# A change to a kernel

A Trainium2 kernel in raw Bass. Each change is traced through the code before it is run; then its result is given, and at the end why.

## The kernel

This version passes the check below. Parts that the changes do not touch are left out, as marked.

~~~python
from contextlib import ExitStack
import numpy as np
import concourse.bass as bass
from concourse import mybir
F32 = mybir.dt.float32
BF16 = mybir.dt.bfloat16
F32R = mybir.dt.float32r
I32 = mybir.dt.int32
ALU = mybir.AluOpType
ACT = mybir.ActivationFunctionType
AX = mybir.AxisListType
P = 128
D = 256
KT = D // P
L = 1024
CH = 512
TT = CH // P
# ... lines 18 to 28 left out
def make_identities(nc, sem, identf, identb):
    identity_zero, identity_one = sem("identity_zero"), sem("identity_one")
    with nc.Block() as block:
        @block.gpsimd
        def _(pool):
# ... lines 34 to 40 left out
def ssm_phase(nc, sem, identf, x, x1, log_lam, lam_imag, b_real, b_imag, c_real, c_imag, d_skip, log_dt,
# ... lines 42 to 48 left out
    with ExitStack() as ctx:
        def sb(name, shape, dt=F32):
            return ctx.enter_context(nc.sbuf_tensor("ssm_" + name, shape, dt))
# ... lines 52 to 67 left out
        moments = [sb(f"moments{k}", [P, TT, 2]) for k in range(2)]
# ... lines 69 to 76 left out
        turned_ps = ctx.enter_context(nc.psum_tensor("ssm_turned", [P, KT, CH], F32))
        x_loaded = [sem(f"ssm_x_loaded{k}") for k in range(2)]
        y_stored = [sem(f"ssm_y_stored{k}") for k in range(2)]
# ... lines 80 to 83 left out
        def rstds(pool, n, k, old):
            pool.wait_ge(moments_done, n + 1)
            nc.gpsimd.tensor_tensor(var_eps[k][:, :], moments[k][:, :, 1], eps[:, :], ALU.add).then_inc(eps_added, 1)
            pool.wait_ge(eps_added, n + 1)
            if old:
                pool.wait_ge(xn_ready, n - 1)
            nc.gpsimd.tensor_tensor(rstd[k][:, :], var_eps[k][:, :], minus_half[:, :], ALU.pow).then_inc(rstd_ready, 1)
# ... lines 91 to 102 left out
        def scale(dve, n, k, old):
            dve.wait_ge(rstd_ready, n + 1)
            if old:
                dve.wait_ge(turned, KT * (n - 1))
# ... lines 107 to 110 left out
        def low(dve, n, k):
            for f in range(KT):
                dve.wait_ge(xnT_ready, KT * n + f + 1)
                nc.vector.tensor_tensor(xnT_lo[k][:, f, :], turned_ps[:, f, :], xnT[k][:, f, :],
                                        ALU.subtract).then_inc(xnT_lo_ready, 1)
        def evacuate(act, n, k, old):
            act.wait_ge(turned, KT * n + 1)
            if old:
                act.wait_ge(out_ready, n - 1)
            for f in range(KT):
                if f:
                    act.wait_ge(turned, KT * n + f + 1)
                nc.scalar.activation(xnT[k][:, f, :], turned_ps[:, f, :], ACT.Copy).then_inc(xnT_ready, 1)
        def turn(pe, n, k, first):
            pe.wait_ge(xn_ready, n + 1)
            if not first:
                pe.wait_ge(xnT_lo_ready, KT * n)
            for f in range(KT):
                for t in range(TT):
                    last = pe.transpose(turned_ps[:, f, t * P:(t + 1) * P], xn[k][:, t, f * P:(f + 1) * P],
                                        identf[:, :])
                last.then_inc(turned, 1)
        with ExitStack() as pre:
            def sbp(name, shape, dt=F32):
                return pre.enter_context(nc.sbuf_tensor("ssm_pre_" + name, shape, dt))
# ... lines 136 to 172 left out
            with nc.Block() as block:
                @block.sync
                def _(sp):
                    sp.dma_start(xt[0][:, :, :], xs[0]).then_inc(x_loaded[0], 16)
                    with nc.allow_non_contiguous_dma(reason="a few short columns, once"):
                        for dst, src in column_loads:
                            sp.dma_start(dst, src).then_inc(columns_loaded, 16)
                        for dst, src in loads:
                            sp.dma_start(dst, src).then_inc(loaded, 16)
                    sp.dma_start(xt[1][:, :, :], xs[1]).then_inc(x_loaded[1], 16)
                @block.gpsimd
                def _(pool):
                    step = Chain(pool, pool_step)
                    nc.gpsimd.memset(eps[:, :], EPS).then_inc(const_ready, 1)
                    nc.gpsimd.memset(minus_half[:, :], -0.5).then_inc(const_ready, 1)
# ... lines 188 to 198 left out
                    pool.wait_ge(const_ready, 2)
                    rstds(pool, 0, 0, False)
                @block.vector
                def _(dve):
# ... lines 203 to 231 left out
                    dve.wait_ge(loaded, 16 * len(loads))
# ... lines 233 to 247 left out
                    v.tensor_tensor(ang[:, :], ang[:, :], tmp[:, :], ALU.subtract).then_inc(angle_ready, 1)
# ... lines 249 to 262 left out
                    v.tensor_tensor(steps[:, :], steps[:, :], tmp[:, :], ALU.subtract).then_inc(cos_angle_ready, 1)
# ... lines 264 to 274 left out
                def _(act):
# ... lines 276 to 282 left out
                def _(pe):
                    pe.wait_ge(loaded, 16 * len(loads))
# ... lines 285 to 302 left out
        with nc.Block() as block:
            @block.sync
            def _(sp):
# ... lines 306 to 310 left out
                def store(n, k):
                    sp.wait_ge(y_ready, n + 1)
                    sp.dma_start(x1s[n], y[k][:, :, :]).then_inc(y_stored[k], 16)
# ... lines 314 to 320 left out
                for k in range(2):
                    sp.wait_ge(y_stored[k], 16 * 2)
                for dst, chunk, loaded in next_loads(x1s):
                    sp.dma_start(dst, chunk).then_inc(loaded, 16)
                for n in range(2 * (n_steps - 1) - 1, n_chunks):
                    store(n, n % 2)
                for k in range(2):
                    sp.wait_ge(y_stored[k], 16 * n_steps)
            @block.gpsimd
            def _(pool):
# ... lines 331 to 333 left out
                def residual_bias(n, it, k, old):
# ... lines 335 to 337 left out
                    nc.gpsimd.tensor_tensor(xb[k][:, :, :], xt[k][:, :, :],
                                            bias_row[:, :].unsqueeze(1).to_broadcast([P, TT, D]),
                                            ALU.add).then_inc(xb_ready, 1)
# ... lines 341 to 346 left out
            def _(dve):
                def scan(n, k, old):
# ... lines 349 to 353 left out
                    nc.vector.tensor_tensor(u[:, :], u_cos[:, :], u_sin[:, :], ALU.add).then_inc(u_ready, 1)
                    dve.wait_ge(u_ready, n + 1)
                    nc.vector.tensor_tensor_scan(w[k][:, :], decay[:, 0:1].to_broadcast([P, CH]), u[:, :],
                                                 w[1 - k][:, CH - 1:CH] if k else 0.0,
                                                 ALU.mult, ALU.add).then_inc(w_ready, 1)
# ... lines 359 to 363 left out
                def residual(n, it, k, old):
                    dve.wait_ge(out_ready, n + 1)
                    dve.wait_ge(xb_ready, n + 1)
                    if old:
                        dve.wait_ge(y_stored[k], 16 * it)
                    nc.vector.tensor_tensor(y[k][:, :, :], out_ps[:, :, :], xb[k][:, :, :],
                                            ALU.add).then_inc(y_ready, 1)
# ... lines 371 to 390 left out
            def _(act):
# ... lines 392 to 396 left out
            def _(pe):
# ... lines 398 to 425 left out
                def slot(n, k, first, old):
                    turn(pe, n + 1, 1 - k, False)
# ... lines 428 to 433 left out
                        slot(2 * it + k, k, False, True)
                slot(2 * (n_steps - 1), 0, False, True)
                out(2 * (n_steps - 1) + 1, 1, False)
# ... lines 437 to 443 stand in the diff
            [sem("ffn_" + n) for n in names])
def ffn_phase(nc, sem, shared, start, name, identf, x1, x2, cn, gc, adaptive_range, early=None):
    HALF, QUARTER = D // 2, D // 4
    CHAINS = 2 * NCH
    SLOTS = 3 * CHAINS
    PAIRS = SLOTS // 2
    n_steps = x1.shape[0] // 2
    end = start + n_steps
# ... lines 452 to 455 left out
    with ExitStack() as ctx:
        def sb(n, shape, dt=F32):
            return ctx.enter_context(nc.sbuf_tensor(name + n, shape, dt))
        def psum(n, shape):
            return ctx.enter_context(nc.psum_tensor(name + n, shape, F32))
        def sems(names):
            return [sem(name + n) for n in names.split()]
        w1, w2, w3 = sb("w1", [P, KT, D]), sb("w2", [P, KT, P]), sb("w3", [P, 64])
        w4 = sb("w4", [P, 2])
        g1w, g2w, g3w = sb("g1w", [P, KT, P]), sb("g2w", [P, 64]), sb("g3w", [64, P])
        g3col = sb("g3col", [64, 1])
        b1, b2, b3 = sb("b1", [P, KT]), sb("b2", [P, 1]), sb("b3", [P, 1])
# ... lines 468 to 474 left out
        carrier, base_carrier, base_ones = sb("carrier", [1, CHAINS]), sb("base_carrier", [1, CHAINS]), sb("base_ones", [1, 1])
        xt = early or [sb(f"x{c}", [P, TT, D]) for c in range(CHAINS)]
        z0 = [[sb(f"z{s}_{c}", [P, TT, D]) for s in range(3 if c == 0 else 2)] for c in range(CHAINS)]
        y = [sb(f"y{c}", [P, TT, D]) for c in range(CHAINS)]
        uv0_of_0 = [sb(f"uv0_0_{s}", [P, TT, 2 * D]) for s in range(2)]
        uv0_of = [None] + [sb(f"uv0_{c}", [P, TT, 2 * D]) for c in range(1, CHAINS)]
        uv1 = [sb(f"uv1_{c}", [P, TT, 2 * D]) for c in range(CHAINS)]
# ... lines 482 to 488 stand in the diff
        moments = [[sb(f"moments{s}_{c}", [P, TT, 2]) for s in range(3 if c == 0 else 2)] for c in range(CHAINS)]
        std = [[sb(f"std{s}_{c}", [P, TT]) for s in range(3 if c == 0 else 2)] for c in range(CHAINS)]
        var_eps = sb("var_eps", [P, TT])
        rstd = [sb(f"rstd{c}", [P, TT]) for c in range(CHAINS)]
        tanh_token = sb("tanh_token", [P, TT, 2])
        c_pos = [[sb(f"c_pos{i}_{j}", [P, TT, 2]) for j in range(2)] for i in range(3)]
        c_neg = [sb(f"c_neg{j}", [P, TT, 2]) for j in range(2)]
        a_two, b_two = [[sb(f"{n}{j}", [P, TT, 2]) for j in range(2)] for n in ("a_two", "b_two")]
        b_pos, b_neg = [[sb(f"{n}{j}", [P, TT, 2]) for j in range(2)] for n in ("b_pos", "b_neg")]
        a_std = [sb(f"a_std{j}", [P, TT, 2]) for j in range(2)]
        prod, prod_a, prod_b, a_three = [sb(n, [P, TT, 2]) for n in ("prod", "prod_a", "prod_b", "a_three")]
        sums = sb("sums", [P, CHAINS, KT])
        g1, g2 = sb("g1", [P, 2]), sb("g2", [64, 2])
        tanh_global = sb("tanh_global", [P, 2])
        kappa = sb("kappa", [P, 2, 2])
        zT_ps = psum("zTp", [P, CH])
        uv_ps = [psum(f"uvp{k}", [P, 2 * D]) for k in range(2)]
        turned_ps = psum("turned", [P, KT, CH])
        h2_ps, h3_ps, token_ps = psum("h2p", [P, 512]), psum("h3p", [P, 512]), psum("tp", [P, 512])
        global_ps = token_ps[:, 256:262]
# ... lines 509 to 519 stand in the diff
        def of_batch(sets, it, c):
            return sets[c][it % len(sets[c])]
        zT_at_start = [(zT_hi, zT_lo), (zT_hi_other, zT_lo_other)]
        banks_at_start = [(zT_ps[:, :], h2_ps[:, :]), (turned_ps[:, 0, :], turned_ps[:, 1, :])]
# ... lines 524 to 527 left out
        def steps(run):
            for it in range(start, end):
                run(it, it % 2, it == start, it >= end - 2, it == end - 1)
        w1_load = (w1[:, :, :], cn_w1.rearrange("(k p) n -> p k n", p=P))
        loads = [
            (w2[:, :, :], cn_w2.rearrange("(k p) n -> p k n", p=P)),
            (w3[:, :], cn_w3),
            (g1w[:, :, :], gc_w1.rearrange("(k p) n -> p k n", p=P)),
            (g2w[:, :], gc_w2), (g3col[:, :], gc_w3),
# ... lines 537 to 542 left out
        with nc.Block() as block:
            @block.sync
            def _(sp):
# ... lines 546 to 548 left out
                def store(it, c):
                    sp.wait_ge(y_ready, CHAINS * it + c + 1)
                    sp.dma_start(ys[CHAINS * (it - start) + c], y[c][:, :, :]).then_inc(y_stored[c], 16)
                with nc.allow_non_contiguous_dma(reason="a few short columns, once"):
                    if not early:
                        sp.dma_start(xt[0][:, :, :], xs[0]).then_inc(x_loaded[0], 16)
                    sp.dma_start(w1_load[0], w1_load[1]).then_inc(w1_loaded, 16)
# ... lines 556 to 558 left out
                    sp.wait_ge(const_ready, 6)
                    for dst, src in loads:
                        sp.dma_start(dst, src).then_inc(loaded, 16)
# ... lines 562 to 580 left out
                for c in range(CHAINS):
                    sp.wait_ge(y_stored[c], 16 * end)
            @block.gpsimd
            def _(pool):
                g = nc.gpsimd
                g.memset(eps[:, :], EPS).then_inc(const_ready, 1)
                g.memset(minus_half[:, :], -0.5).then_inc(const_ready, 1)
                g.memset(ones2[:, :, :], 1.0).then_inc(const_ready, 1)
                g.memset(minus_ones2[:, :, :], -1.0).then_inc(const_ready, 1)
                g.memset(w4[:, :], 0.0).then_inc(const_ready, 1)
                g.memset(base_ones[:, :], 1.0).then_inc(const_ready, 1)
                pool.wait_ge(const_ready, 6)
                def rstds(it, s, c):
                    n = CHAINS * it + c
                    pool.wait_ge(moments_done, n + 1)
                    g.tensor_tensor(var_eps[:, :], of_batch(moments, it, c)[:, :, 1], eps[:, :], ALU.add).then_inc(eps_added, 1)
                    pool.wait_ge(eps_added, n + 1)
                    g.tensor_tensor(rstd[c][:, :], var_eps[:, :], minus_half[:, :], ALU.pow).then_inc(rstd_ready, 1)
                    pool.wait_ge(rstd_ready, n + 1)
                    g.tensor_tensor(of_batch(std, it, c)[:, :], var_eps[:, :], rstd[c][:, :], ALU.mult).then_inc(std_ready, 1)
                    pool.wait_ge(std_ready, n + 1)
                def after_two(it, j):
                    pool.wait_ge(coupling_ready, PAIRS * it + 2 + j + 1)
                    one, two = c_pos[0][j], c_pos[1][j]
                    g.tensor_tensor(b_two[j][:, :, :], one[:, :, :], two[:, :, :], ALU.add)
                    g.tensor_tensor(prod[:, :, :], one[:, :, :], two[:, :, :], ALU.mult).then_inc(prod_ready, 1)
# ... lines 607 to 613 stand in the diff
                    g.tensor_tensor(prod_a[:, :, :], three[:, :, :], b_two[j][:, :, :], ALU.mult)
                    g.tensor_tensor(prod_b[:, :, :], three[:, :, :], a_two[j][:, :, :], ALU.mult).then_inc(prods_ready, 1)
                    pool.wait_ge(prods_ready, n + 1)
                    g.tensor_tensor(a_three[:, :, :], a_two[j][:, :, :], prod_a[:, :, :], ALU.subtract)
                    g.tensor_tensor(b_pos[j][:, :, :], b_two[j][:, :, :], prod_b[:, :, :], ALU.add).then_inc(b_pos_ready, 1)
                    pool.wait_ge(b_pos_ready, n + 1)
                    for k in range(2):
# ... lines 621 to 654 stand in the diff
                def measure(it, s, c):
                    take_stats(it, c)
                    aggregate(it, s, c)
                def take_stats(it, c):
# ... lines 659 to 662 left out
                def aggregate(it, s, c):
                    n = CHAINS * it + c
                    before = it - len(moments[c])
                    if before >= start:
                        dve.wait_ge(base_ready, CHAINS * before + c + 1)
                    dve.wait_ge(stats_done, n + 1)
                    v.memset(carrier[:, c:c + 1], 0.0)
                    for t in range(TT):
                        last = v.bn_aggr(of_batch(moments, it, c)[:, t, :], stats[c % 2][:, t, :])
# ... lines 672 to 681 left out
                def low(it, c, f):
                    dve.wait_ge(zT_hi_ready, KT * (CHAINS * it + c) + f + 1)
                    v.tensor_tensor(zT_lo[:, f, :], zT_ps[:, :], zT_hi[:, f, :], ALU.subtract).then_inc(zT_lo_ready, 1)
                def low_at_start(c, f):
# ... lines 686 to 688 left out
                    hi, lo = zT_at_start[c % 2]
                    v.tensor_tensor(lo[:, f, :], banks_at_start[c % 2][f], hi[:, f, :], ALU.subtract).then_inc(zT_lo_ready, 1)
                def couple(it, p):
                    g, i, j = PAIRS * it + p, p // 2, p % 2
                    if i == 0:
                        dve.wait_ge(global_ready, 3 * (it + 1))
                        v.tensor_scalar(kappa[:, j, 0:1], tanh_global[:, j:j + 1], ar_cols[:, 2:3], 0.1, ALU.mult,
                                        ALU.add).then_inc(kappa_pos, 1)
# ... lines 697 to 700 left out
                    dve.wait_ge(token_ready, g + 1)
# ... lines 702 to 704 left out
                    v.tensor_scalar(c_pos[i][j][:, :, :], tanh_token[:, :, :], ar_cols[:, 0:1], kappa[:, j, 0:1],
                                    ALU.mult, ALU.add).then_inc(coupling_ready, 1)
# ... lines 707 to 723 left out
                def finish(it, s, c):
                    k, j = c % 2, c // 2
                    dve.wait_ge(base_ready, CHAINS * it + c + 1)
# ... lines 727 to 735 left out
                def behind(it, s, p):
# ... lines 737 to 743 left out
                    elif p < 4:
                        rotate(s, CHAINS + c)
                        rotate(s, CHAINS + c + 1)
                def step(it, s, first, second_last, last):
                    for m in range(SLOTS):
                        c = prepared_in(m)
                        if c is not None and not last and m != 2:
# ... lines 751 to 754 left out
                        if m == 0 and not last:
                            measure(it + 1, 1 - s, 1)
                        if m == 0 and not first:
# ... lines 758 to 764 stand in the diff
                        if m == 1 and not last:
                            normalise(it + 1, 1 - s, 1)
                        if m in (4, 6) and not last:
                            measure(it + 1, 1 - s, m // 2)
                        if m in (4, 6) and not first:
                            finish(it - 1, 1 - s, m // 2)
                        if m in (5, 7) and not last:
# ... lines 772 to 774 left out
                        if m == 10 and not second_last:
                            measure(it + 2, s, 0)
                        if m == 11 and not second_last:
# ... lines 778 to 781 left out
                dve.wait_ge(w1_loaded, 16)
                for p0, p1, f, at, of, sign in signs:
                    last = v.tensor_scalar(wuv_hi[p0:p1, f, at:at + D], w1[p0:p1, of, :], sign, None, ALU.mult)
                last.then_inc(weights_rounded, 1)
                normalise(start, 0, 0)
                dve.wait_ge(weights_rounded, 1)
                for p0, p1, f, at, of, sign in signs:
                    last = v.scalar_tensor_tensor(out=wuv_lo[p0:p1, f, at:at + D], in0=w1[p0:p1, of, :], scalar=sign,
                                                  in1=wuv_hi[p0:p1, f, at:at + D].bitcast(F32), op0=ALU.mult, op1=ALU.subtract)
                last.then_inc(weights_ready, 1)
# ... lines 792 to 799 left out
                            measure(start, 0, c + 2)
                dve.wait_ge(loaded, 16 * len(loads))
                v.tensor_scalar(half_bias[:, :], half_bias[:, :], 0.5, None, ALU.mult)
# ... lines 803 to 809 stand in the diff
                for c in range(CHAINS):
                    finish(end - 1, 1, c)
            @block.scalar
            def _(act):
                a = nc.scalar.activation
                def high(it, c, f, old):
                    act.wait_ge(zT_turned, KT * (CHAINS * it + c) + f + 1)
                    if old:
                        act.wait_ge(uv_full, TT * (CHAINS * it + c))
                    a(zT_hi[:, f, :], zT_ps[:, :], ACT.Copy, accum_out=sums[:, c, f:f + 1]).then_inc(zT_hi_ready, 1)
                def keep(it, s, c, t):
                    n = TT * (CHAINS * it + c) + t
                    act.wait_ge(uv_full, n + 1)
                    if t == 0 and c and (not isinstance(it, int) or it > start):
                        act.wait_ge(rotated, 3 * CHAINS * (it - 1) + (4, 4, 8, 8)[c])
                    a(uv0(s, c)[:, t, :], uv_ps[t % 2][:, :], ACT.Copy).then_inc(uv_free, 1)
                def gelu3(it, p, old):
                    g = PAIRS * it + p
                    act.wait_ge(h3_done, g + 1)
                    if old:
                        act.wait_ge(token_done, g)
                    a(h3[:, :], h3_ps[:, :], ACT.Gelu, bias=b3[:, 0:1]).then_inc(h3_ready, 1)
                def tanh(it, p, old):
                    g = PAIRS * it + p
                    act.wait_ge(token_done, g + 1)
                    if old:
                        act.wait_ge(coupling_ready, g)
                    a(tanh_token[:, :, :], token_ps[:, 0:2 * TT].rearrange("p (t k) -> p t k", k=2), ACT.Tanh,
                      bias=b4_half, scale=0.5).then_inc(token_ready, 1)
                def gelu2(it, m, old):
                    g, k = SLOTS * it + m, m % 2
                    act.wait_ge(h2_done, g + 1)
# ... lines 842 to 855 stand in the diff
                        a(g1[:, :], global_ps[:, 0:2], ACT.Gelu, bias=gb1[:, 0:1], scale=1.0 / L).then_inc(global_ready, 1)
                    elif part == 1:
                        a(g2[:, :], global_ps[0:64, 2:4], ACT.Gelu, bias=gb2[:, 0:1]).then_inc(global_ready, 1)
                    else:
                        a(tanh_global[:, :], global_ps[:, 4:6], ACT.Tanh, bias=gb3_half, scale=0.5).then_inc(global_ready, 1)
                def step(it, s, first, second_last, last):
                    for m in range(SLOTS):
                        old = not first or m >= 2
# ... lines 864 to 896 stand in the diff
                    for f in range(KT):
                        act.wait_ge(zT_turned, KT * (CHAINS * start + c) + f + 1)
                        if c >= 2:
# ... lines 900 to 908 left out
                act.wait_ge(columns_ready, 1)
                steps(step)
                it = end - 1
                gelu2(it, SLOTS - 1, True)
# ... lines 913 to 915 left out
            def _(pe):
                mm = pe.matmul
# ... lines 918 to 928 left out
                def products(it, c, tiles, first, parts):
                    pe.wait_ge(zT_lo_ready, KT * (CHAINS * it + c + 1))
                    for t in tiles:
# ... lines 932 to 935 left out
                        for i, (z, w) in enumerate(terms):
                            for f in range(KT):
                                last = mm(uv_ps[t % 2][:, :], z[:, f, cols], w[:, f, :], start=(i == 0 and f == 0),
                                          stop=(i == len(terms) - 1 and f == KT - 1))
                        last.then_inc(uv_full, 1)
                def turn(it, s, m, first):
                    g, c, i = SLOTS * it + m, m % CHAINS, m // CHAINS
                    if i == 0:
                        pe.wait_ge(uv_free, TT * (CHAINS * it + c + 1))
                    else:
                        done = (1, 2, 5, 6, 9, 10, 11, 12)[m - CHAINS]
                        pe.wait_ge(rotated, 3 * CHAINS * it + done)
                    if not first:
                        pe.wait_ge(h1_ready, g)
                    of = uv0(s, c) if i == 0 else uv1[c]
                    for f in range(KT):
                        for t in range(TT):
                            last = pe.transpose(turned_ps[:, f, t * P:(t + 1) * P], of[:, t, f * P:(f + 1) * P], identf[:, :])
# ... lines 954 to 964 stand in the diff
                    pe.wait_ge(h2_ready, 2 * g + 2)
                    if not first:
                        pe.wait_ge(h3_ready, g)
                    for k in range(2):
                        last = mm(h3_ps[64 * k:64 * k + 64, :], w3[:, :], h2[k][:, :], start=True, stop=True)
                    last.then_inc(h3_done, 1)
                def layer4(it, p, first):
                    g = PAIRS * it + p
                    pe.wait_ge(h3_ready, g + 1)
                    if not first:
                        pe.wait_ge(token_ready, g)
                    for t in range(TT):
                        last = mm(token_ps[:, 2 * t:2 * t + 2], h3[:, t * P:(t + 1) * P], w4[:, :], start=True, stop=True)
                    last.then_inc(token_done, 1)
                def context(it, part, first):
                    n = 3 * it
                    if part == 0:
                        if not first:
                            pe.wait_ge(token_ready, PAIRS * it - 1)
                            pe.wait_ge(global_ready, n)
                        for i, (h, f) in enumerate([(h, f) for h in range(NCH) for f in range(KT)]):
                            last = mm(global_ps[:, 0:2], g1w[:, f, :], sums[:, h:CHAINS:NCH, f], start=(i == 0),
                                      stop=(i == NCH * KT - 1))
                    elif part == 1:
                        pe.wait_ge(global_ready, n + 1)
                        last = mm(global_ps[0:64, 2:4], g2w[:, :], g1[:, :], start=True, stop=True)
                    else:
                        pe.wait_ge(global_ready, n + 2)
                        last = mm(global_ps[:, 4:6], g3w[:, :], g2[:, :], start=True, stop=True)
                    last.then_inc(global_done, 1)
                def step(it, s, first, second_last, last):
                    for m in range(SLOTS):
# ... lines 997 to 1011 stand in the diff
                            if pair is not None:
                                layer4(it, pair, first and pair == 0)
                            elif not first:
                                layer4(it - 1, PAIRS - 1, False)
                            if c is not None:
                                both_products(it + 1, c)
# ... lines 1018 to 1030 stand in the diff
                    pe.wait_ge(z0_ready, CHAINS * start + c + 1)
                    if c >= 2:
                        pe.wait_ge(zT_lo_ready, KT * (CHAINS * start + c - 1))
                    for f in range(KT):
                        for t in range(TT):
                            last = pe.transpose(banks_at_start[c % 2][f][:, t * P:(t + 1) * P],
                                                of_batch(z0, start, c)[:, t, f * P:(f + 1) * P], identf[:, :])
                        last.then_inc(zT_turned, 1)
                turn_at_start(0)
                pe.wait_ge(weights_ready, 1)
# ... lines 1041 to 1045 left out
                pe.wait_ge(columns_ready, 1)
# ... lines 1047 to 1051 left out
def attention_phase(nc, sem, identf, identb, x2, x3, wqkv, bqkv, wproj, bproj, qk_scratch, v_scratch):
# ... lines 1053 to 1058 left out
    KROWS, GROUP = 3 * HD, 64
    SHIFT = KROWS
    ROWS = GROUP + KROWS + 1
    PARTS = 2
# ... lines 1063 to 1104 left out
        before = X_PROLOGUE + sum(x_count(i) for i in range(b)) if isinstance(b, int) else \
# ... lines 1106 to 1115 left out
    with ExitStack() as ctx:
        def sb(n, shape, dt=F32):
            return ctx.enter_context(nc.sbuf_tensor("att_" + n, shape, dt))
        def psum(n, shape):
            return ctx.enter_context(nc.psum_tensor("att_" + n, shape, F32))
# ... lines 1121 to 1134 left out
        parts = sb("parts", [P, 4, PARTS, CH], F32R)
# ... lines 1136 to 1141 left out
        stats, moments = sb("stats", [P, TT, 6]), sb("moments", [P, TT, 2])
# ... lines 1143 to 1200 left out
        with nc.Block() as block:
            @block.sync
            def _(sp):
                def load_x(hb, s):
                    sp.dma_start(xt[s][:, :, :], xs[hb]).then_inc(x_loaded[s], 16)
                def store_part(hb, s, j):
# ... lines 1207 to 1213 left out
                    sp.dma_start(qk_scratch[s, side].rearrange("r (o p) t -> o p r t", p=P)[o],
                                 parts[:, j, :, :].bitcast(F32)).then_inc(side_stored[side], 16)
# ... lines 1216 to 1224 left out
                def store_v(hb, s, turn):
                    sp.wait_ge(v_ready, 2 * hb + 2)
                    if not isinstance(turn, int) or turn > 0:
                        sp.wait_ge(v_loaded[s], 16 * turn)
# ... lines 1229 to 1286 left out
                with nc.allow_non_contiguous_dma(reason="a few short columns, once"):
# ... lines 1288 to 1291 left out
                    for dst, src in loads:
                        sp.dma_start(dst, src).then_inc(loaded, 16)
# ... lines 1294 to 1297 left out
                sp.wait_ge(const_ready, 2)
# ... lines 1299 to 1307 left out
                sp.wait_ge(const_ready, 4)
# ... lines 1309 to 1329 left out
            def _(pool):
# ... lines 1331 to 1333 left out
                g.memset(staged[0][:, :, :], 0.0).then_inc(const_ready, 1)
                g.memset(staged[1][:, :, :], -1.0).then_inc(const_ready, 1)
                def rstds(hb):
                    pool.wait_ge(moments_done, hb + 1)
                    g.tensor_tensor(var_eps[:, :], moments[:, :, 1], eps[:, :], ALU.add).then_inc(eps_added, 1)
                    pool.wait_ge(eps_added, hb + 1)
                    g.tensor_tensor(rstd[:, :], var_eps[:, :], minus_half[:, :], ALU.pow).then_inc(rstd_ready, 1)
# ... lines 1341 to 1347 left out
                def split(hb, j, index):
                    n = 6 * (hb - 3) + j
                    k = n % len(full)
                    pool.wait_ge(x_free, index + 1 - X_PROLOGUE)
                    if j < KT:
                        high, low = xnT[0][:, j, :], xnT[1][:, j, :]
                    else:
                        high, low = parts[:, j - KT, 0, :], parts[:, j - KT, 1, :]
                        pool.wait_ge(side_stored[(j - KT) // 2], 32 * hb)
                    g.tensor_copy(high, full[k][:, :]).then_inc(rounded, 1)
                    pool.wait_ge(rounded, n + 1)
                    g.tensor_tensor(low, full[k][:, :], high.bitcast(F32), ALU.subtract).then_inc(split_done, 1)
# ... lines 1360 to 1389 left out
                def make_masks():
                    drawn = Chain(pool, mask_ready)
                    for group in range(2):
                        rows, row = slice(GROUP * group, GROUP * (group + 1)), slice(GROUP * group, GROUP * group + 1)
                        for half in range(2):
                            m = places[rows, half, :]
                            drawn(g.affine_select(out=m, in_=m, pattern=[[-1, P]], compare_op=ALU.not_equal, fill=1.0,
                                                  base=GROUP * half, channel_multiplier=1))
                            m = places[rows, 2 + half, :]
                            drawn(g.affine_select(out=m, in_=m, pattern=[[1, P]], compare_op=ALU.not_equal, fill=1.0,
                                                  base=1 - GROUP * (1 + half), channel_multiplier=1))
                        m = mask[rows, 0, :, :]
                        drawn(g.affine_select(out=m, in_=m, pattern=[[0, 2], [1, GROUP]], compare_op=ALU.is_ge, fill=-1e30,
                                              base=0, channel_multiplier=-1))
                        m = mask[rows, 1, :, :]
                        drawn(g.affine_select(out=m, in_=m, pattern=[[0, 2], [-1, GROUP]], compare_op=ALU.is_ge, fill=-1e30,
                                              base=GROUP - 1, channel_multiplier=-1))
# ... lines 1407 to 1417 left out
                def bias(b, r):
# ... lines 1419 to 1469 left out
            def _(dve):
# ... lines 1471 to 1549 left out
                def add(b, r, index):
# ... lines 1551 to 1554 left out
                def slot(b, q):
# ... lines 1556 to 1569 left out
                    if q in (0, 2) and (more, None, more2)[q]:
                        hb, s, turn = ((2 * b + 3, 1, b + 1), None, (2 * b + 4, 0, b + 2))[q]
# ... lines 1572 to 1629 left out
            def _(act):
# ... lines 1631 to 1640 left out
                def project(hb, j, index):
                    bank = x_bank(index)
                    act.wait_ge(x_full, index + 1)
                    if j < 6 and index >= X_PROLOGUE:
# ... lines 1645 to 1649 left out
                        else:
                            a(full[n % len(full)][:, :], bank[:, :], ACT.Identity,
                              bias=b_qk[:, j - KT:j - KT + 1]).then_inc(x_free, 1)
# ... lines 1653 to 1665 left out
                def turned(r, index):
# ... lines 1667 to 1705 left out
            def _(pe):
                mm = pe.matmul
# ... lines 1708 to 1915 left out
def mixed_layer(nc, ins, out):
# ... lines 1917 to 1921 left out
    with ExitStack() as ctx:
        def sem(name):
            return ctx.enter_context(nc.semaphore(name))
# ... lines 1925 to 1957 left out
~~~

## The check

Each version is built for the chip and then run in the instruction-level simulator with its race detector on. The run must end, and the outputs must be finite and agree with the reference within bounds. A version can fail by a data race, a semaphore race, a deadlock, NaN or inf, wrong values, a read of memory that it has not written, or a refusal by the build. The simulator fills memory that was never written with NaN and refuses most reads of bytes that still belong to an earlier tile.

## Change 1, to the kernel above

~~~diff
--- before.py
+++ after.py
@@ -437,7 +437,7 @@
 def ffn_semaphores(sem):
     names = ("stats_done moments_done eps_added rstd_ready std_ready z0_ready "
              "zT_turned zT_hi_ready zT_lo_ready uv_full uv_free "
-             "turned h1_ready h2_done h2_ready h3_done h3_ready token_done token_ready "
+             "turned h1_ready h1_high_ready h1_split h2_done h2_ready h3_done h3_ready token_done token_ready "
              "global_done global_ready kappa_pos kappa_ready coupling_ready rotated "
              "prod_ready a_two_ready prods_ready b_pos_ready a_std_ready base_ready y_ready").split()
     return ([sem(f"ffn_x_loaded{c}") for c in range(2 * NCH)], [sem(f"ffn_y_stored{c}") for c in range(2 * NCH)],
@@ -482,7 +482,9 @@
         wuv_hi, wuv_lo = sb("wuv_hi", [P, KT, 2 * D], F32R), sb("wuv_lo", [P, KT, 2 * D], F32R)
         zT_hi, zT_lo = sb("zT_hi", [P, KT, CH], F32R), sb("zT_lo", [P, KT, CH], F32R)
         zT_hi_other, zT_lo_other = sb("zT_hi_other", [P, KT, CH], F32R), sb("zT_lo_other", [P, KT, CH], F32R)
+        w2_hi, w2_lo = sb("w2_hi", [P, KT, P], F32R), sb("w2_lo", [P, KT, P], F32R)
         h1 = [sb(f"h1_{k}", [P, KT, CH]) for k in range(2)]
+        h1_hi, h1_lo = [[sb(f"h1_{n}{k}", [P, KT, CH], F32R) for k in range(2)] for n in ("hi", "lo")]
         h2 = [sb(f"h2_{k}", [P, CH]) for k in range(2)]
         h3 = sb("h3", [P, CH])
         stats = [sb(f"stats{k}", [P, TT, 6]) for k in range(2)]
@@ -509,11 +511,11 @@
         x_loaded, y_stored, counted = shared
         (stats_done, moments_done, eps_added, rstd_ready, std_ready, z0_ready,
          zT_turned, zT_hi_ready, zT_lo_ready, uv_full, uv_free,
-         turned, h1_ready, h2_done, h2_ready, h3_done, h3_ready, token_done, token_ready,
+         turned, h1_ready, h1_high_ready, h1_split, h2_done, h2_ready, h3_done, h3_ready, token_done, token_ready,
          global_done, global_ready, kappa_pos, kappa_ready, coupling_ready, rotated,
          prod_ready, a_two_ready, prods_ready, b_pos_ready, a_std_ready, base_ready, y_ready) = counted
-        w1_loaded, loaded, const_ready, weights_rounded, weights_ready, columns_ready = sems(
-            "w1_loaded loaded const_ready weights_rounded weights_ready columns_ready")
+        w1_loaded, loaded, const_ready, weights_rounded, weights_ready, w2_rounded, columns_ready = sems(
+            "w1_loaded loaded const_ready weights_rounded weights_ready w2_rounded columns_ready")
         def column(v, n=P):
             return v.rearrange("(n a) -> n a", a=1) if n == v.shape[0] else \
                 v.rearrange("(n a) -> n a", a=1).to_broadcast([n, 1])
@@ -607,7 +609,7 @@
                     pool.wait_ge(prod_ready, 2 * it + j + 1)
                     g.tensor_tensor(a_two[j][:, :, :], ones2[:, :, :], prod[:, :, :], ALU.subtract).then_inc(a_two_ready, 1)
                     pool.wait_ge(a_two_ready, 2 * it + j + 1)
-                def base(it, s, j):
+                def combine(it, j):
                     n = 2 * it + j
                     pool.wait_ge(coupling_ready, PAIRS * it + 4 + j + 1)
                     three = c_pos[2][j]
@@ -621,34 +623,57 @@
                         g.tensor_tensor(a_std[j][:, :, k], a_three[:, :, k], of_batch(std, it, 2 * j + k)[:, :], ALU.add)
                     g.tensor_tensor(b_neg[j][:, :, :], b_pos[j][:, :, :], minus_ones2[:, :, :], ALU.mult).then_inc(a_std_ready, 1)
                     pool.wait_ge(a_std_ready, n + 1)
-                    for k in range(2):
-                        c = 2 * j + k
-                        if not isinstance(it, int) or it > start:
-                            pool.wait_ge(y_stored[c], 16 * it)
-                        g.tensor_tensor(base_carrier[:, c:c + 1], base_ones[:, :], base_ones[:, :], ALU.mult)
-                        for t in range(TT):
-                            last = g.tensor_scalar(y[c][:, t, :], of_batch(z0, it, c)[:, t, :], a_std[j][:, t, k:k + 1],
-                                                   of_batch(moments, it, c)[:, t, 0:1], ALU.mult, ALU.add)
-                        last.then_inc(base_ready, 1)
+                def base(it, c):
+                    j, k = c // 2, c % 2
+                    if not isinstance(it, int) or it > start:
+                        pool.wait_ge(y_stored[c], 16 * it)
+                    g.tensor_tensor(base_carrier[:, c:c + 1], base_ones[:, :], base_ones[:, :], ALU.mult)
+                    for t in range(TT):
+                        last = g.tensor_scalar(y[c][:, t, :], of_batch(z0, it, c)[:, t, :], a_std[j][:, t, k:k + 1],
+                                               of_batch(moments, it, c)[:, t, 0:1], ALU.mult, ALU.add)
+                    last.then_inc(base_ready, 1)
+                def split(it, m):
+                    g1, k = SLOTS * it + m, m % 2
+                    for f in range(KT):
+                        if f == 0:
+                            pool.wait_ge(h1_high_ready, g1 + 1)
+                            if g1 >= 2:
+                                pool.wait_ge(h2_done, g1 - 1)
+                        else:
+                            pool.wait_ge(h1_ready, g1 + 1)
+                            g.tensor_copy(h1_hi[k][:, f, :], h1[k][:, f, :]).then_inc(h1_split, 1)
+                            pool.wait_ge(h1_split, 3 * g1 + 2)
+                        g.tensor_tensor(h1_lo[k][:, f, :], h1[k][:, f, :], h1_hi[k][:, f, :].bitcast(F32),
+                                        ALU.subtract).then_inc(h1_split, 1)
                 def step(it, s, first, second_last, last):
                     if first:
                         rstds(it + 1, 1 - s, 0)
-                    if not last:
-                        rstds(it + 1, 1 - s, 1)
-                    if not first:
-                        base(it - 1, 1 - s, 1)
-                    if not last:
-                        rstds(it + 1, 1 - s, 2)
-                        rstds(it + 1, 1 - s, 3)
-                    after_two(it, 0)
-                    after_two(it, 1)
-                    if not second_last:
-                        rstds(it + 2, s, 0)
-                    base(it, s, 0)
+                    for m in range(SLOTS):
+                        split(it, m)
+                        if m == 0 and not last:
+                            rstds(it + 1, 1 - s, 1)
+                        if m == 0 and not first:
+                            base(it - 1, 1)
+                        if m == 1 and not first:
+                            combine(it - 1, 1)
+                            base(it - 1, 2)
+                        if m == 2 and not first:
+                            base(it - 1, 3)
+                        if m in (4, 6) and not last:
+                            rstds(it + 1, 1 - s, m // 2)
+                        if m in (7, 9):
+                            after_two(it, (m - 7) // 2)
+                        if m == 10 and not second_last:
+                            rstds(it + 2, s, 0)
+                    combine(it, 0)
+                    base(it, 0)
                 for c in range(CHAINS):
                     rstds(start, 0, c)
                 steps(step)
-                base(end - 1, 1, 1)
+                base(end - 1, 1)
+                combine(end - 1, 1)
+                base(end - 1, 2)
+                base(end - 1, 3)
             @block.vector
             def _(dve):
                 v = nc.vector
@@ -758,7 +783,7 @@
                             finish(it - 1, 1 - s, 0)
                         if m == 0 and not last:
                             low(it + 1, 0, 0)
-                        if m == 0 and not first:
+                        if m == 2 and not first:
                             finish(it - 1, 1 - s, 1)
                         if m == 1 and not first:
                             behind(it - 1, 1 - s, PAIRS - 1)
@@ -803,7 +828,10 @@
                 v.tensor_scalar(ar_cols[:, 0:1], ar[:, :], 0.3, None, ALU.mult)
                 v.tensor_scalar(ar_cols[:, 1:2], ar[:, :], -0.3, None, ALU.mult)
                 v.tensor_scalar(ar_cols[:, 2:3], ar[:, :], 0.7, None, ALU.mult)
-                v.tensor_copy(g3w[:, :], g3col[:, 0:1].to_broadcast([64, P])).then_inc(columns_ready, 1)
+                v.tensor_copy(w2_hi[:, :, :], w2[:, :, :]).then_inc(w2_rounded, 1)
+                v.tensor_copy(g3w[:, :], g3col[:, 0:1].to_broadcast([64, P]))
+                dve.wait_ge(w2_rounded, 1)
+                v.tensor_tensor(w2_lo[:, :, :], w2[:, :, :], w2_hi[:, :, :].bitcast(F32), ALU.subtract).then_inc(columns_ready, 1)
                 dve.wait_ge(columns_ready, 1)
                 steps(step)
                 behind(end - 1, 1, PAIRS - 1)
@@ -842,14 +870,18 @@
                     if old:
                         act.wait_ge(h3_done, PAIRS * it + (m - 2) // 2 + 1)
                     a(h2[k][:, :], h2_ps[:, :], ACT.Gelu, bias=b2[:, 0:1]).then_inc(h2_ready, 1)
-                def gelu1(it, m, old):
+                def gelu1(it, m, old, parts=range(KT)):
                     g, k = SLOTS * it + m, m % 2
-                    for f in range(KT):
+                    for f in parts:
                         act.wait_ge(turned, KT * g + f + 1)
                         if f == 0 and old:
+                            act.wait_ge(h1_split, 3 * (g - 1))
                             act.wait_ge(h2_done, g - 1)
                         last = a(h1[k][:, f, :], turned_ps[:, f, :], ACT.Gelu, bias=b1[:, f:f + 1])
-                    last.then_inc(h1_ready, 1)
+                        if f == 0:
+                            a(h1_hi[k][:, f, :], turned_ps[:, f, :], ACT.Gelu, bias=b1[:, f:f + 1]).then_inc(h1_high_ready, 1)
+                        else:
+                            last.then_inc(h1_ready, 1)
                 def context(it, part):
                     act.wait_ge(global_done, 3 * it + part + 1)
                     if part == 0:
@@ -864,33 +896,34 @@
                         c = prepared_in(m) if not last else None
                         pair = (m - 3) // 2 if m % 2 and m >= 3 else None
                         if m % 2:
+                            if m == 1:
+                                context(it, 2)
+                            if c is not None:
+                                high(it + 1, c, 1, True)
+                            gelu1(it, m, old, (0,))
                             if pair is not None:
                                 gelu3(it, pair, not first or pair > 0)
                             elif not first:
                                 gelu3(it - 1, PAIRS - 1, True)
-                            if m == 1:
-                                context(it, 2)
-                            if c is not None:
-                                high(it + 1, c, 1, True)
-                            gelu1(it, m, old)
-                            gelu2(it, m - 1, not first or m >= 3)
+                            gelu1(it, m, old, (1,))
                             if pair is not None:
                                 tanh(it, pair, not first or pair > 0)
                             elif not first:
                                 tanh(it - 1, PAIRS - 1, True)
+                            gelu2(it, m - 1, not first or m >= 3)
                             if c is not None:
                                 for t in range(TT):
                                     keep(it + 1, 1 - s, c, t)
                         else:
                             if c is not None:
                                 high(it + 1, c, 0, True)
+                            if m == 0:
+                                context(it, 0)
+                            gelu1(it, m, old)
                             if m:
                                 gelu2(it, m - 1, not first or m >= 3)
                             elif not first:
                                 gelu2(it - 1, SLOTS - 1, True)
-                            if m == 0:
-                                context(it, 0)
-                            gelu1(it, m, old)
                             if m == 0:
                                 context(it, 1)
                 def high_at_start(c):
@@ -954,11 +987,18 @@
                         last.then_inc(turned, 1)
                 def layer2(it, m, first):
                     g, k = SLOTS * it + m, m % 2
-                    pe.wait_ge(h1_ready, g + 1)
+                    pe.wait_ge(h1_high_ready, g + 1)
                     if not first:
                         pe.wait_ge(h2_ready, g)
                     for f in range(KT):
-                        last = mm(h2_ps[:, :], w2[:, f, :], h1[k][:, f, :], start=(f == 0), stop=(f == KT - 1))
+                        if f:
+                            pe.wait_ge(h1_split, 3 * g + 2)
+                        mm(h2_ps[:, :], w2_hi[:, f, :], h1_hi[k][:, f, :], start=(f == 0), stop=False)
+                        mm(h2_ps[:, :], w2_lo[:, f, :], h1_hi[k][:, f, :], start=False, stop=False)
+                    for f in range(KT):
+                        if f:
+                            pe.wait_ge(h1_split, 3 * g + 3)
+                        last = mm(h2_ps[:, :], w2_hi[:, f, :], h1_lo[k][:, f, :], start=False, stop=(f == KT - 1))
                     last.then_inc(h2_done, 1)
                 def layer3(it, p, first):
                     g = PAIRS * it + p
@@ -997,15 +1037,15 @@
                         c = prepared_in(m) if not last else None
                         pair = (m - 3) // 2 if m % 2 and m >= 3 else None
                         if m % 2:
-                            if pair is not None:
-                                layer3(it, pair, first and pair == 0)
-                            elif not first:
-                                layer3(it - 1, PAIRS - 1, False)
                             if m == 1:
                                 context(it, 2, first)
                             if c is not None:
                                 turn_z(it + 1, 1 - s, c, 1, False)
                             turn(it, s, m, False)
+                            if pair is not None:
+                                layer3(it, pair, first and pair == 0)
+                            elif not first:
+                                layer3(it - 1, PAIRS - 1, False)
                             layer2(it, m - 1, first and m == 1)
                             if m == 1:
                                 pe.wait_ge(global_ready, 3 * (it + 1))
@@ -1018,13 +1058,13 @@
                         else:
                             if c is not None:
                                 turn_z(it + 1, 1 - s, c, 0, False)
+                            if m == 0:
+                                context(it, 0, first)
+                            turn(it, s, m, first and m == 0)
                             if m:
                                 layer2(it, m - 1, False)
                             elif not first:
                                 layer2(it - 1, SLOTS - 1, False)
-                            if m == 0:
-                                context(it, 0, first)
-                            turn(it, s, m, first and m == 0)
                             if m == 0:
                                 context(it, 1, first)
                 def turn_at_start(c):
~~~

### Trace

1. The hunks in order.
 - `ffn_semaphores` and the unpacking of `counted` gain `h1_high_ready h1_split`; `w2_rounded` joins the local semaphores.
 - New SBUF: `w2_hi`, `w2_lo`, and `h1_hi`, `h1_lo` (two each, F32R).
 - Pool: `base(it, s, j)` becomes `combine(it, j)` plus a per-chain `base(it, c)`; `split(it, m)` is added; `step` loops over 12 slots, and the tail changes.
 - DVE: `finish(it - 1, 1 - s, 1)` moves from m = 0 to m = 2, and `w2` is split before `columns_ready`.
 - ACT: `gelu1` is split by f and writes `h1_hi` for f = 0; `gelu1`, `gelu2`, `gelu3`, `tanh` and `context` are reordered.
 - PE: `layer2` becomes six F32R matmuls into `h2_ps`; `turn` now precedes `layer3`/`layer2`.

2. Names. `h1_high_ready, h1_split` stand after `h1_ready` in both the string and the tuple, so the positions agree. Inside `split`, `g1` is a local integer that hides the tile `g1` only there; `g` is still `nc.gpsimd`. Closed.

3. Does SBUF still hold everything? CHAINS = 4, KT = 2, TT = 4.
 - Weights: 2048 + 1024 + 256 + 8 + 1024 + 256 + 512 = 5128.
 - `xt` 16384, `z0` 9 x 4096 = 36864, `y` 16384: running 74760.
 - `uv0_of_0` 16384, `uv0_of` 24576, `uv1` 32768: 148488.
 - `wuv` 8192, the four zT buffers 16384, `h1` 8192, `h2` 4096, `h3` 2048: 187400.
 - New: 2 x 1024 + 4 x 4096 = 18432, giving 205832.
 The Trainium skill's SBUF page gives about 208 KiB usable, 212992 bytes. Statistics, coupling tiles and identities add about 2.5 KiB, so some 4.5 KiB remain. Small tiles in lines 468 to 474 and the outer allocations are left out, so this is tight, but nothing printed exceeds the limit.

4. The `w2` split. DVE has waited for all `loaded`. `w2_hi` increments `w2_rounded`, DVE waits for 1, and only then does `w2_lo` read `w2_hi`. `columns_ready` sits on that last instruction, after the `g3w` copy on the same queue (strict FIFO per the Trainium skill's TensorE page). PE has `pe.wait_ge(columns_ready, 1)`. All six matmuls have F32R on both sides. Closed.

5. `h1_split` counts three per slot: low f = 0, high f = 1, low f = 1. For g = 0, the Pool waits 2 before the last subtract, so the third increment cannot precede the value 2. PE waits 3g + 2 for `h1_hi` f = 1, which also covers low f = 0, then 3g + 3 for low f = 1. `h1_hi` f = 0 is covered by `h1_high_ready`, which fires on the second ACT instruction, after `h1` f = 0 on the same engine. Every new byte has a writer before its read.

6. Reuse of `h1[k]`, slot g over slot g - 2. ACT waits `h1_split >= 3 * (g - 1)`, so the Pool has finished slot g - 2, and `h2_done >= g - 1`, so PE has too. The Pool waits `h2_done >= g1 - 1` before writing `h1_lo` and `h1_hi` f = 1. `turn` waits `h1_ready >= g`, which comes after both f = 0 activations in ACT's queue. No overlap is left.

7. Can PE, ACT and Pool wait in a circle over the slots? At m = 1: PE turns slot 1 after `h1_ready` for slot 0. ACT `gelu1(1, (0,))` needs only `turned`, as `old` is false. `layer2(0)` needs the Pool's `split(0)`, whose inputs come from `gelu1(0)`. At m = 2, `gelu1` needs `h1_split >= 3` and `h2_done >= 1`, both from slot 0. PE puts `turn(2)` before `layer2(1)`, and `turn(2)` needs `h1_ready >= 2`, from ACT at m = 1. This runs, as long as the Pool is not stopped between splits.

8. The Pool's other work in the loop. At m = 0, after `split(it, 0)`, the order is:
 `if m == 0 and not last: rstds(it + 1, 1 - s, 1)`
 `if m == 0 and not first: base(it - 1, 1)`
 `rstds` begins with `pool.wait_ge(moments_done, n + 1)`, n = 4(it + 1) + 1. Its producer is DVE's `measure(it + 1, 1 - s, 1)` at m = 0, whose `aggregate` has:
 `before = it - len(moments[c])`, then `dve.wait_ge(base_ready, CHAINS * before + c + 1)`.
 For c = 1, `len(moments[1])` is 2. Is the base of that earlier batch already done when DVE waits?

9. By hand with start = 0.
 - Step 0: `measure(1, ., 1)` has before = -1 < start, so no wait. `base(-1, 1)` is skipped because `first`. At the end the Pool runs `combine(0, 0)` and `base(0, 0)`: `base_ready` = 1.
 - Step 1, not last: DVE at m = 0 runs `aggregate(2, ., 1)`, before = 0, and waits for `base_ready >= 2`. The second increment comes from `base(0, 1)`.
 - The Pool in step 1, m = 0: `split(1, 0)`, then `rstds(2, ., 1)`, which waits for `moments_done >= 10`. Chain 0 of batch 2 (m = 10 of step 0) is the ninth; the tenth is the very `aggregate(2, ., 1)` that DVE holds back.
 - `base(0, 1)` stands behind that `rstds` in the Pool's queue.
 So DVE waits for the Pool's `base(0, 1)`, and the Pool waits for DVE's `aggregate(2, ., 1)`. In the old code `base(it, s, 0)` did chains 0 and 1 at the end of the step, so `base_ready` was already 2.

10. Does this need a third step? Yes: with `n_steps` = 2, step 1 is `last` and `rstds` is skipped. `n_steps = x1.shape[0] // 2`, and the batch size is left out. But chain 0's three sets in `z0` and `moments`, and the `not second_last` branches with `it + 2`, have a use only with at least three steps. The tail's `finish(end - 1, 1, c)` suggests an even step count, hence four or more.

11. Remaining places. `combine(it - 1, 1)` waits for coupling 4(it - 1)-batch pairs finished by `behind` work at m = 1 or earlier on DVE; `finish(it - 1, ., 1)` at m = 2 then needs `base_ready` for chain 1 only, done on the Pool at m = 0. `base(it - 1, 3)` at m = 2 precedes `finish` of chains 2 and 3 at m = 4 and 6. `measure(it + 1, ., 2)` at m = 4 needs `base(it - 1, 2)` from m = 1. These orders are consistent; only chain 1 at m = 0 is reversed.

12. Weighing. The circle in step 9 holds on every schedule once a third batch pair exists, because both queues are in order and each count has a single source. The space margin is tight but secondary. The forecast is a deadlock between Pool and DVE at the second step of the first FFN phase; the main doubt is the unseen batch size.

Verdict before the run: it deadlocks (chance of passing: 10 in 100).

### Result

The version deadlocked.

~~~text
DeadlockException: Deadlock detected!
simulate(): machine quiescent with 29 timeline(s) still parked — deadlock:
  core 0 I-1137: parked on SemWait { wait: SyncWait { sync_type: semaphore, id: 143, ant_name: Some("ffn_y_ready"), wait_mode: sem_ge_imm, wait_value: Some(1), wait_reg: None }, receive_overhead_ns: 0 }
  core 0 I-1434: parked on SemWait { wait: SyncWait { sync_type: semaphore, id: 111, ant_name: Some("ffn_moments_done"), wait_mode: sem_ge_imm, wait_value: Some(10), wait_reg: None }, receive_overhead_ns: 35 }
  core 0 I-2894: parked on SemWait { wait: SyncWait { sync_type: semaphore, id: 142, ant_name: Some("ffn_base_ready"), wait_mode: sem_ge_imm, wait_value: Some(2), wait_reg: None }, receive_overhead_ns: 11 }
  core 0 I-4537: parked on SemWait { wait: SyncWait { sync_type: semaphore, id: 125, ant_name: Some("ffn_h2_done"), wait_mode: sem_ge_imm, wait_value: Some(14), wait_reg: None }, receive_overhead_ns: 4 }
[cut]
~~~

## Trying a fix

Step 9 found it. `ffn_moments_done` 10 is the Pool's wait in `rstds(2, ., 1)`, and `ffn_base_ready` 2 is DVE's in `aggregate(2, ., 1)`. `base(0, 1)`, the missing increment, must precede that `rstds` in the Pool's queue. The message is cut after four waits.

~~~diff
--- before.py
+++ after.py
@@ -651,8 +651,8 @@
                     for m in range(SLOTS):
                         split(it, m)
+                        if m == 0 and not first:
+                            base(it - 1, 1)
                         if m == 0 and not last:
                             rstds(it + 1, 1 - s, 1)
-                        if m == 0 and not first:
-                            base(it - 1, 1)
                         if m == 1 and not first:
                             combine(it - 1, 1)
~~~

`base(0, 1)` needs only `combine(0, 0)` from the previous step, so it raises `base_ready` to 2, DVE finishes `aggregate`, and `rstds` gets its tenth count. Counts and space do not change. Chains 2 and 3 already have their bases before m = 4 and 6. The remaining risk is a race or a second circle through left-out DVE or SP lines, such as the store order after `finish` moved to m = 2. Chance of passing: 80 in 100.

The patched version deadlocked.

~~~text
DeadlockException: Deadlock detected!
simulate(): machine quiescent with 9 timeline(s) still parked — deadlock:
  Core 0: DVE waits for an instruction of its own.
  The program has branches, so an instruction said to be still to come may never run.
  Core 0: DVE is stuck at I-2915 (EventSemaphore, just before kernel.py:704): ffn_y_ready (Sem143) is 1 and must be >= 2. DVE I-2928 (TensorScalarPtr, kernel.py:757) would add 1, but comes 12 instructions after this wait, on the same engine; 62 more instructions would add to it.
  Core 0: PL is stuck at I-1488 (EventSemaphore, just before kernel.py:646): ffn_h1_high_ready (Sem123) is 16 and must be >= 17. ACT I-4573 (Activation, kernel.py:882) would add 1, but comes 8 instructions after I-4559, where ACT is stuck; 175 more instructions would add to it.
[cut]
~~~

### A second try, on top of the first

The first fault is gone: `ffn_base_ready` and `ffn_moments_done` no longer block, and a fault behind it shows. DVE waits for `ffn_y_ready` 2, which stands at 1. Line 704 falls in the left-out lines after `aggregate`, so the wait is likely in `normalise(2, ., 1)` at m = 1. Line 757 lies in `finish`; the missing second increment is `finish(0, ., 1)`, which the change moved to m = 2, behind that wait in DVE's own queue. The Pool's `ffn_h1_high_ready` 17 in `split(1, 4)` is a follower: ACT is stuck before line 882. The rest is cut. A repair needs this `finish` before that `normalise`; chains 2 and 3 already finish at m = 4 and 6, before m = 5 and 7. The old place, m = 0, serves, since `base(it - 1, 1)` now also runs at m = 0.

~~~diff
--- before.py
+++ after.py
@@ -784,5 +784,5 @@
                         if m == 0 and not last:
                             low(it + 1, 0, 0)
-                        if m == 2 and not first:
+                        if m == 0 and not first:
                             finish(it - 1, 1 - s, 1)
                         if m == 1 and not first:
~~~

At m = 0 `finish(0, ., 1)` needs `base_ready` 2, which the Pool gives after `split(1, 0)`. That split needs ACT's slot-12 `gelu1`, whose printed inputs include no later DVE work. Then `y_ready` is 2 before m = 1. In the last step the same order holds without `measure`. The Pool already passed m = 3, so its bases for chains 2 and 3 are sound. Left-out waits, a race or accuracy could still fail. Chance of passing: 83 in 100.

The patched version passed the check.

The run confirms both reorderings together on the check's inputs; it was not run on a chip. The swap was also run alone and cleared the first circle. The patch cures both faults. It gives up the move of chain 1's `finish` to m = 2, and the next batch's `rstds` now stands behind `base(it - 1, 1)`. The second try guessed that the left-out wait is in `normalise`.

## Why change 1 failed

The rule comes from the code: each engine's queue is in order, so a wait cannot be met by an instruction behind it, nor by an instruction of another engine that stands behind a wait for such an instruction. Before the change, `base(it, s, 0)` did chains 0 and 1 at the end of the step, ahead of the next step's `rstds`.

The second fault is the same rule within one queue. DVE waited for a `finish` that it would itself issue later. Likely the wait guards the chain 1 set of `z0` that `normalise` is about to overwrite: chain 1 has two sets, so batch it + 1 reuses the set of batch it - 1, which that batch's `finish` reads. Before the change, `finish(it - 1, 1 - s, 1)` at m = 0 stood ahead of `normalise(it + 1, 1 - s, 1)` at m = 1.

A chip would hang too: these are real semaphore waits.

The trace in hindsight. Step 9 decided the first fault and holds. Step 11 missed the second: "only chain 1 at m = 0 is reversed" is false, since `finish(it - 1, 1 - s, 1)` at m = 2 also stood behind `normalise` at m = 1. Its phrase "coupling 4(it - 1)-batch pairs" is false as well: PAIRS is 12 / 2 = 6, so `combine(it - 1, 1)` waits for 6(it - 1) + 6. Its claim about `behind` rests on left-out lines. Step 10 inferred at least three batches, and the first deadlock settles that. Step 3's doubt about space is settled too: the failing version reached simulation, and the patched version adds no tile and passed.

To carry over. When part of a block's work moves later in an engine's queue, as chain 1's `base` did, check for each consumer of its count whether that part now stands behind a wait which the consumer itself feeds, directly or through other engines. Where buffer sets are reused, their number gives the batch waited for. Do the same for each call moved later in one queue: look for a wait on its count between the old place and the new.
